# A change to a kernel

A Trainium2 kernel in raw Bass. Each change is traced through the code before it is run; then its result is given, and at the end why.

## The inputs

From the reference program:

~~~python
kernel_name = 'mk_gnn_preln_d1_gnn_r8_4cb004'
~~~

The reference program's inputs, by name, type and shape:

~~~text
x: float32 [6250, 96]
src: int32 [100000]
dst: int32 [100000]
edge_attr_4: float32 [100000, 4]
L0_gnn_W_node: float32 [96, 96]
L0_gnn_b_node: float32 [96]
L0_gnn_g_node: float32 [96]
L0_gnn_beta_node: float32 [96]
L0_gnn_W_edge: float32 [4, 96]
L0_gnn_b_edge: float32 [96]
L0_gnn_g_edge: float32 [96]
L0_gnn_beta_edge: float32 [96]
L0_gnn_W_msg: float32 [288, 96]
L0_gnn_b_msg: float32 [96]
L0_gnn_g_msg: float32 [96]
L0_gnn_beta_msg: float32 [96]
~~~

## The kernel

This version passes the check below. Parts that the changes do not touch are left out, as marked.

~~~python
import concourse.bass as bass
from concourse import mybir
from contextlib import ExitStack
N, E, C, EF = 6250, 100000, 96, 4
P = 128
TILE = P
TPG = 4
GROUP = TPG * TILE
NG = -(-E // GROUP)
NTILES = NG * TPG
LAST_EDGES = E - (NG - 1) * GROUP
LAST_TILES = -(-LAST_EDGES // TILE)
LAST_ROWS = LAST_EDGES - (LAST_TILES - 1) * TILE
EP = NG * GROUP
WIN = 96
NB = -(-(N + WIN) // P)
NP = NB * P
NQ = -(-NB // 4)
EPS = 1e-5
STACK = (("hi", "hi"), ("hi", "mid"), ("hi", "lo"), ("mid", "hi"), ("mid", "mid"), ("lo", "hi"))
EROWS = EF + 1
KROWS = len(STACK) * EROWS
TWIN = 30
REL_T, REL_G = KROWS, KROWS + 3
KX = KROWS + 6
ROWS, ROW_F = EP // 1024, 1024
ROW_LAST = E - (ROWS - 1) * ROW_F
SPLIT_F = EROWS * EP // P
OFF_N, OFF_F = 8, SPLIT_F // 8
REL_N = 2 * ROW_F // GROUP
BODY = 4
# ... lines 32 to 37 stand in the diff
RAW_CHUNK = 2
NODE_CHUNK = -(-N // LOOPS)
GEN_WINS = -(-N // WIN)
M1 = C + 1
RAMP_AT = P
WN_AT = RAMP_AT + WIN
# ... lines 44 to 50 stand in the diff
RAW_LOOPS = 3
P1_PEELED = Q_LOOPS + RAW_LOOPS
MLP_CHUNK = N // (P1_LOOPS + 1)
FAR = tuple(range(NG - BODY - 2, NG - BODY))
FAR_T = len(FAR) * TPG
FAR_BY_ACT = 88
# ... lines 57 to 64 stand in the diff
    p_table = nc.dram_tensor("p_table", (NP, C), fp32, kind="Internal").ap()
    q_table = nc.dram_tensor("q_table", (NP, C), fp32, kind="Internal").ap()
    x_stack = nc.dram_tensor("x_stack", (KX, EP), bf16, kind="Internal").ap()
    with ExitStack() as ctx:
        def sb(name, shape, dt=fp32):
            return ctx.enter_context(nc.sbuf_tensor(name, shape, dt))
        def sem(name):
            return ctx.enter_context(nc.semaphore(name))
        ring = sb("ring", [P, RING * TPG * C])
        splits_at = RING * TPG * C - -(-3 * SPLIT_F // 2)
        node_at = splits_at - NB * C
        splits_slot, node_slot = splits_at // (TPG * C), node_at // (TPG * C)
# ... lines 77 to 82 stand in the diff
        node_t, edge_f = big_b[0:C, :], big_b[:, 0:SPLIT_F]
        res = sb("res", [C, NODE_CHUNK])
        xs = sb("xs", [P, 4, 2 * GROUP], bf16)
        src_idx = sb("src_idx", [P, NTILES], i32)
        bases = sb("bases", [1, NG + NTILES], i32)
        row_base = sb("row_base", [ROWS, 10], i32)
        row_first = sb("row_first", [ROWS, 10])
        r_sb = sb("r_sb", [P, 2, 2 * GROUP])
        rel_sq = r_sb[0:ROWS, :, :]
        hm = sb("hm", [P, BODY, TPG, HW])
        rel_out = hm[:, :, :, :].rearrange("p j t w -> p (j t w)").bitcast(bf16)[0:ROWS, 0:6 * ROW_F].rearrange(
# ... lines 94 to 98 left out
        gram = sb("gram", [M1, M1])
        gen_i = sb("gen_i", [P, TPG], i32)
        far4 = sb("far4", [P, TPG])
        edge_st = sb("edge_st", [C, NG, 6])
        node_st = sb("node_st", [C, P1_LOOPS + 1, 6])
        ln_buf = sb("ln_buf", [P, 2, 6 * (NB + RAW * TPG)])
        ln_st = ln_buf[:, 0, :].rearrange("p (b s) -> p b s", s=6)
        ln_w = ln_buf[:, 1, :].rearrange("p (s b) -> p s b", s=6)
        far = ln_buf[:, :, :].rearrange("p a f -> p (a f)")[:, 0:FAR_T * C]
        ident_b = sb("ident_b", [P, P], bf16)
        ones = sb("ones", [P, 1])
        pk = sb("pk", [P, PACKED])
# ... lines 111 to 116 stand in the diff
        we_stack = sb("we_stack", [P, P], bf16)
        hot_coef = sb("hot_coef", [P, WIN], bf16)
        sc = sb("sc", [C, 16])
        t_col = sb("t_col", [C, M1])
        fold = sb("fold", [C, M1])
        diag = sb("diag", [C, C])
        s_diag = sb("s_diag", [M1, C])
        bad = sb("bad", [P, 12])
        flag = sb("flag", [1, 1], i32)
        ln_rstd, ln_mean, ln_shift = ln_w[:, 3, :], ln_w[:, 4, :], ln_w[:, 5, :]
        pa = ctx.enter_context(nc.psum_tensor("pa", [P, 2, 512], fp32))
        pb = ctx.enter_context(nc.psum_tensor("pb", [P, 2, 512], fp32))
        pc = ctx.enter_context(nc.psum_tensor("pc", [P, 2, 512], fp32))
        pd = ctx.enter_context(nc.psum_tensor("pd", [P, 2, 512], fp32))
        B_NODE, G_NODE, BT_NODE, G_EDGE, BT_EDGE, G_MSG, BT_MSG = range(7)
# ... lines 132 to 166 left out
        raw_done = [sem(f"raw_done{k}") for k in range(RAW // RAW_CHUNK)]
# ... lines 168 to 175 left out
        sqrt_asked = sem("sqrt_asked")
# ... lines 177 to 180 left out
        p1_lin = sem("p1_lin")
        p1_relu = sem("p1_relu")
        p1_stat = sem("p1_stat")
        main_ready = sem("main_ready")
# ... lines 185 to 190 stand in the diff
        edge_relu = sem("edge_relu")
        hot_lin = sem("hot_lin")
        hot_built = sem("hot_built")
        pre_summed = sem("pre_summed")
        pre_added = sem("pre_added")
        msg_relu = sem("msg_relu")
        win_summed = sem("win_summed")
        win_added = sem("win_added")
        gram_added = sem("gram_added")
# ... lines 200 to 215 left out
        fold_ready = sem("fold_ready")
# ... lines 217 to 226 left out
        def num(i, j):
            return i * BODY + j
        def exists(i, j):
            return not isinstance(i, int) or 0 <= num(i, j) < NG
        def wait(eng, s, value):
            if not isinstance(value, int) or value > 0:
                eng.wait_ge(s, value)
        def tiles(i, j):
            return LAST_TILES if isinstance(i, int) and num(i, j) == NG - 1 else TPG
        def passes(eng, body):
            body(0)
            with eng.Fori(1, LOOPS - 2) as i:
                body(i)
            body(LOOPS - 2)
            body(LOOPS - 1)
        assert MLP_CHUNK * (P1_LOOPS + 1) == N and NQ <= 4 * Q_LOOPS + 1
        assert RAW == 4 * RAW_LOOPS and N_RAW == N_RAW_EARLY + Q_LOOPS
        def p1_passes(eng, body, tail):
            for i in range(P1_PEELED):
                body(i)
            with eng.Fori(P1_PEELED, P1_LOOPS) as i:
# ... lines 248 to 254 stand in the diff
                return first + (early * h if h <= BACKLOG else early * BACKLOG + late)
            return range(due(g), due(g + 1)) if g < FAR[0] - BODY else ()
        def far_indices(engine, p):
            at_tile = FAR[0] * TPG
            _, at_node = nc.values_load_multi_w_load_instructions(
                src_idx[p:p + 1, at_tile:at_tile + FAR_T], [engine], min_val=0, max_val=N,
                skip_runtime_bounds_check_because="a node of an edge, below N by the kind of input")
            return at_node
        def p1_quads(i, k):
            if not isinstance(i, int) or i >= Q_LOOPS:
# ... lines 265 to 300 left out
        block = ctx.enter_context(nc.Block())
        @block.sync
        def _(sp):
            def stack_rows(k):
                rows = x_stack[k * EROWS:(k + 1) * EROWS, :].rearrange("r e -> (r e)")
                return rows.rearrange("(p f) -> p f", p=P)
            sp.dma_start(src_idx[:, 0:RAW * TPG], src_cols[:, 0:RAW * TPG]).then_inc(src_first, 16)
            for c in range(NB // LN_CHUNK):
                b0 = c * LN_CHUNK
                sp.dma_start(zn[:, b0:b0 + LN_CHUNK, :], x_nodes[:, b0:b0 + LN_CHUNK, :]).then_inc(x_in[c], 16)
            sp.wait_ge(zeroed, 1)
            sp.dma_start(big_a[C:P, :].rearrange("c (a b) -> c a b", b=NP // 10),
                         zeros[0:P - C, :].unsqueeze(1).to_broadcast([P - C, 10, NP // 10])).then_inc(h_zeroed, 16)
            sp.dma_start(edge_f, edge_rows).then_inc(edge_in, 16)
# ... lines 315 to 328 left out
            def load_p1(i, units=4):
                for k in range(units):
                    u = i * 4 + k
                    wait(sp, p1_lin, u - 3)
                    sp.dma_start(xs[0:KROWS, k, :], x_stack[0:KROWS, bass.ts(u, 2 * GROUP)]).then_inc(p1_x[k], 16)
# ... lines 334 to 338 left out
            def load_far(n):
# ... lines 340 to 343 left out
                sp.dma_start(far[p:p + 1, t * C:(t + 1) * C], p_table[bass.ds(far_nodes[t], 1), :]).then_inc(
# ... lines 345 to 359 left out
            sp.dma_start(agg[0:C, :].rearrange("c (a b) -> c a b", b=NP // 10),
                         zeros[0:C, :].unsqueeze(1).to_broadcast([C, 10, NP // 10])).then_inc(agg_zeroed, 16)
            sp.dma_start(agg[C:M1, :].rearrange("c (a b) -> c a b", b=NP // 16),
                         zeros[C:M1, 0:NP // 16].unsqueeze(1).to_broadcast([1, 16, NP // 16])).then_inc(agg_zeroed, 16)
            def load_res(i):
                wait(sp, node_added, i)
                n = node_cols(i)
                sp.dma_start(res[:, 0:n], x_t[:, bass.ds(i * NODE_CHUNK, n)]).then_inc(res_in, 16)
            sp.wait_ge(p1_lin, NG // 2)
# ... lines 369 to 373 left out
            with sp.If(outside < 1):
                for g in range(NG):
                    i, j = at(0, g)
                    if g % 2 == 0:
                        wait(sp, hot_lin, g - 2)
                        sp.dma_start(xs[0:KX, j // 2, :], x_stack[:, g * GROUP:(g + 2) * GROUP]).then_inc(
                            x_main[j // 2], 16)
                        _, at_node = nc.values_load_multi_w_load_instructions(
                            bases[0:1, NG + g * TPG:NG + (g + 2) * TPG], [mybir.EngineType.SP], min_val=0,
                            max_val=N - 1,
                            skip_runtime_bounds_check_because="a node of an edge, below N by the kind of input")
                    wait(sp, pre_summed, g - 3)
                    for t in range(tiles(0, g)):
                        sp.dma_start(w3q[M1:M1 + TWIN, j, t, :],
# ... lines 388 to 393 stand in the diff
                for k in range(len(FAR)):
                    sp.wait_ge(far_in[k], 16 * sum(n % FAR_T // TPG == k for n in range(FAR_P1)))
                with sp.Fori(0, NG) as g:
                    sp.wait_ge(gen_turn, g + 1)
                    sp.dma_start(xs[0:KX, 0, 0:GROUP], x_stack[:, bass.ds(g * GROUP, GROUP)]).then_inc(gen_x, 16)
                    sp.dma_start(gen_i[:, :], dst_cols[:, bass.ds(g * TPG, TPG)]).then_inc(gen_dst, 16)
                    sp.dma_start(src_idx[:, 0:TPG], src_cols[:, bass.ds(g * TPG, TPG)]).then_inc(gen_dst, 16)
                passes(sp, load_res)
# ... lines 402 to 404 left out
                    out_stored, 16)
            sp.wait_ge(out_stored, 16 * NQ)
        @block.gpsimd
        def _(pool):
# ... lines 409 to 415 stand in the diff
                    in_offset=bass.IndirectOffsetOnAxis(ap=idx, axis=0)).then_inc(done, 16)
            pool.wait_ge(src_first, 16)
            for g in range(RAW):
                gather(g, x_rows, raw_done[g // RAW_CHUNK])
            pool.sem_inc(gathered, RAW)
            pool.wait_ge(src_in, 16)
            pool.wait_ge(p_stored, 16 * NQ)
# ... lines 423 to 429 stand in the diff
                        if g == node_slot:
# ... lines 431 to 437 stand in the diff
                        pool.wait_ge(gather_done[m % 4], 64 * (m // 4) + 16 * tiles(0, by_pool[m]))
                        pool.sem_inc(gathered, 1)
            with pool.Else():
                pool.wait_ge(q_stored, 16 * NQ)
                pool.wait_ge(p_kept, NQ + RAW)
                with pool.Fori(0, NG) as g:
# ... lines 444 to 446 left out
                    for t in range(TPG):
                        row_gather(t, p_table, src_idx[:, t:t + 1], gen_rows)
                        row_gather(TPG + t, q_table, gen_i[:, t:t + 1], gen_rows)
        @block.scalar
        def _(act):
            act.dma_start(src_idx[:, RAW * TPG:NTILES], src_cols[:, RAW * TPG:NTILES]).then_inc(src_in, 16)
            act.dma_start(pk[:, :], packed).then_inc(consts_in, 16)
            act.dma_start(we5[:, :], w_edge).then_inc(we_in, 16)
            act.dma_start(dst_i, dst_rows).then_inc(dst_in, 16)
            act.dma_start(row_base[:, :], row_bases).then_inc(dst_in, 16)
            act.dma_start(bases[:, :], tile_bases).then_inc(dst_in, 16)
# ... lines 458 to 460 left out
            def keep_p(q):
                act.wait_ge(p_made, q + 1)
                nc.scalar.copy(rows_of(q).rearrange("p b c -> p (b c)"), pc[:, q % 2, 0:C * quad(q)]).then_inc(p_kept, 1)
            def split(s):
                act.wait_ge(split_step, 2 * s) if s else act.wait_ge(edge_in, 16)
                nc.scalar.copy(splits[:, s, :], edge_f).then_inc(split_step, 1)
# ... lines 467 to 478 left out
            for c in range(N_LN):
                rows, b0, n = ln_blocks(c)
                act.wait_ge(z_scales, c + 1)
                for b in range(ln_by_act(c)):
                    last = nc.scalar.activation(rows[:, b, :], rows[:, b, :], ACT.Identity,
                                                bias=ln_shift[:, b0 + b:b0 + b + 1],
                                                scale=ln_rstd[:, b0 + b:b0 + b + 1])
                last.then_inc(z_by_act, 1)
# ... lines 487 to 495 left out
            for k in range(2):
                nc.scalar.square(rel_sq[:, k, :], rel_out[:, 3 * k, :]).then_inc(rel_squared, 1)
                act.wait_ge(rel_squared, k + 1)
                nc.scalar.copy(rel_out[:, 3 * k + 1, :], rel_sq[:, k, :]).then_inc(rel_high, 1)
# ... lines 500 to 509 left out
            def p1_unit(i, k):
                u = i * 4 + k
                act.wait_ge(p1_lin, u + 1)
                wait(act, p1_stat, u - 1)
# ... lines 514 to 526 left out
            def p1_body(i, units=4):
# ... lines 528 to 530 left out
                nc.scalar.activation(node_t[:, bass.ds(i * MLP_CHUNK, MLP_CHUNK)], pd[0:C, 0, 0:MLP_CHUNK], ACT.Relu,
                                     bias=vec[:, B_NODE:B_NODE + 1]).then_inc(node_relu, 1)
            p1_passes(act, p1_body, lambda i: p1_body(i, P1_TAIL))
            act.wait_ge(sqrt_asked, 1)
            nc.scalar.sqrt(sc[:, 4:6], sc[:, 2:4]).then_inc(sqrt_done, 1)
# ... lines 536 to 538 left out
            with act.If(outside < 1):
                def keep_edges(i, j):
# ... lines 541 to 545 left out
                    wait(act, pre_summed, g - 1)
                    nc.scalar.activation(r_sb[:, j % 2, 0:n], pa[:, j % 2, 0:n], ACT.Relu).then_inc(edge_relu, 1)
                def keep_messages(i, j):
# ... lines 549 to 552 left out
                    wait(act, win_summed, g - 3)
                    act.wait_ge(pre_added, g + 1)
# ... lines 555 to 560 left out
                def load_far(n):
# ... lines 562 to 565 left out
                    act.dma_start(far[p:p + 1, t * C:(t + 1) * C], p_table[bass.ds(far_nodes[t], 1), :]).then_inc(
                        far_in[t // TPG], 16)
                far_nodes = None
                act.wait_ge(src_in, 16)
                for g in range(NG):
                    keep_edges(0, g + 2)
# ... lines 572 to 577 stand in the diff
                    nc.scalar.activation(r_sb[0:M1, 0, 0:GROUP], pa[0:M1, 0, :], ACT.Relu).then_inc(gen_relu, 1)
                    act.wait_ge(gen_pre, g + 1)
                    nc.scalar.activation(hm[:, 0, :, WIN:WIN + C],
                                         pc[:, 0, 0:TPG * C].rearrange("p (t c) -> p t c", c=C),
                                         ACT.Relu).then_inc(gen_msg, 1)
            act.wait_ge(sqrt_asked, 2)
            nc.scalar.sqrt(sc[:, 12:13], sc[:, 11:12]).then_inc(sqrt_done, 1)
        @block.tensor
        def _(pe):
            pe.wait_ge(consts_in, 16)
            def turn(q):
# ... lines 589 to 592 left out
                wait(pe, h_kept, q - 1 if q < NQ else q)
                for b in range(quad(q)):
                    last = nc.tensor.transpose(turned(q)[:, 128 * b:128 * b + 128], rows_of(q)[:, b, :], ident[:, :])
                last.then_inc(z_turned, 1)
            def table(q, w, made):
                for b in range(quad(q)):
                    last = nc.tensor.matmul(pc[:, q % 2, C * b:C * b + C], h_of(q)[:, 128 * b:128 * b + 128], w[:, :],
                                            start=True, stop=True)
                last.then_inc(made, 1)
            turn(0)
            pe.wait_ge(h_zeroed, 16)
            for q in range(NQ):
# ... lines 605 to 607 left out
                wait(pe, p_kept, q - 1)
                table(q, w1, p_made)
            pe.wait_ge(p_kept, NQ)
            def place(k, part):
                wait(pe, part_off, k - 1)
# ... lines 613 to 620 left out
            nc.tensor.matmul(pd[0:1, 0, 0:8], ones[:, :], bad[:, 4:12], start=True, stop=True).then_inc(bad_counted, 1)
# ... lines 622 to 629 left out
            def p1_unit(i, k):
                u = i * 4 + k
                pe.wait_ge(p1_x[k], i * 16 + 16)
                wait(pe, p1_relu, u - 1)
                for half in range(2):
                    last = nc.tensor.matmul((pa, pb)[k % 2][0:M1, half, :], we_stack[:, 0:M1],
                                            xs[:, k, half * GROUP:(half + 1) * GROUP], start=True, stop=True)
                last.then_inc(p1_lin, 1)
# ... lines 638 to 644 left out
                for q in p1_quads(i, k):
                    wait(pe, q_kept, q - 1)
                    table(q, w2, q_made)
            def p1_body(i, units=4):
                for k in range(units):
                    p1_unit(i, k)
                wait(pe, node_relu, i)
# ... lines 652 to 655 left out
            nc.tensor.matmul(pd[0:M1, 0, 0:C], t_col[:, :], w3[:, :], start=True, stop=True).then_inc(shift_made, 1)
            def keep_clock(n):
                for _ in range(n):
                    nc.tensor.matmul(pa[:, 1, :], ident_b[:, :], xs[:, 1, 0:GROUP], start=True, stop=True)
# ... lines 660 to 662 left out
            with pe.If(outside < 1):
                def edges(i, j):
# ... lines 665 to 667 left out
                    g, n = num(i, j), tiles(i, j)
                    if j % 2 == 0:
                        pe.wait_ge(x_main[j // 2], i * 16 + 16)
                    wait(pe, edge_relu, g - 1)
                    nc.tensor.matmul(pa[:, j % 2, 0:n * TILE], we_stack[:, :],
                                     xs[:, j // 2, j % 2 * GROUP:j % 2 * GROUP + n * TILE],
                                     start=True, stop=True).then_inc(edge_lin, 1)
                    wait(pe, hot_built, g - 1)
                    for t in range(n):
                        at_edge = j % 2 * GROUP + t * TILE
                        last = nc.tensor.matmul(pb[:, j % 2, t * WIN:(t + 1) * WIN],
                                                xs[:, j // 2, at_edge:at_edge + TILE], hot_coef[:, :],
                                                start=True, stop=True)
                    last.then_inc(hot_lin, 1)
                def products(i, j):
                    i, j = at(i, j)
                    if not exists(i, j):
                        return
                    g, n = num(i, j), tiles(i, j)
                    pe.wait_ge(edge_relu, g + 1)
                    pe.wait_ge(q_in[j], i * (16 * TPG) + 16 * n)
                    wait(pe, msg_relu, g - 1)
                    for t in range(n):
                        last = nc.tensor.matmul(pc[:, j % 2, t * C:(t + 1) * C], r_sb[:, j % 2, t * TILE:(t + 1) * TILE],
                                                w3q[:, j, t, :], start=True, stop=True)
                    last.then_inc(pre_summed, 1)
                def window_sum(i, j):
                    g, n = num(i, j), tiles(i, j)
                    pe.wait_ge(msg_relu, g + 1)
# ... lines 697 to 705 stand in the diff
                def fast(i):
                    for j in range(BODY):
                        edges(i, j + 2)
# ... lines 709 to 716 stand in the diff
                    pe.wait_ge(gen_x, g * 16 + 16)
                    nc.tensor.matmul(pa[0:M1, 0, :], we_stack[:, 0:M1], xs[:, 0, 0:GROUP],
                                     start=True, stop=True).then_inc(gen_lin, 1)
                    pe.wait_ge(gen_relu, g + 1)
                    for t in range(TPG):
                        last = nc.tensor.matmul(pc[:, 0, t * C:(t + 1) * C], r_sb[0:M1, 0, t * TILE:(t + 1) * TILE],
                                                w3q[0:M1, 0, 0, :], start=True, stop=True)
                    last.then_inc(gen_sum, 1)
                    pe.wait_ge(gen_msg, g + 1)
                    for t in range(TPG):
                        last = nc.tensor.matmul(pd[0:M1, 1, 0:M1], hm[:, 0, t, WIN:HW], hm[:, 0, t, WIN:HW],
                                                start=(t == 0), stop=(t == TPG - 1))
                    last.then_inc(gen_gram, 1)
                    with pe.Fori(0, GEN_WINS) as w:
                        pe.wait_ge(gen_hot, g * GEN_WINS + w + 1)
                        for t in range(TPG):
                            last = nc.tensor.matmul(pd[0:M1, 0, 0:WIN], hm[:, 0, t, WIN:HW], hm[:, 0, t, 0:WIN],
                                                    start=(t == 0), stop=(t == TPG - 1))
                        last.then_inc(gen_win, 1)
            keep_clock(W_SCALES)
            pe.wait_ge(fold_ready, 1)
            nc.tensor.transpose(pa[0:M1, 0, 0:C], fold[:, :], ident[0:C, 0:C]).then_inc(fold_turned, 1)
# ... lines 739 to 741 left out
            for q in range(NQ):
                wait(pe, out_ready, q - 3)
# ... lines 744 to 746 left out
        def _(dve):
            steps = [0]
            def link(ins):
                steps[0] += 1
                ins.then_inc(dve_step, 1)
                dve.wait_ge(dve_step, steps[0])
# ... lines 753 to 762 left out
            def ln_stats(c):
                rows, b0, n = ln_blocks(c)
# ... lines 765 to 768 left out
                for b in range(n):
                    last = V.bn_stats(ln_st[:, b0 + b, :], rows[:, b, :])
# ... lines 771 to 777 left out
                V.tensor_scalar(w[:, 2, :], w[:, 1, :], 1.0 / C, EPS, ALU.mult, ALU.add).then_inc(ln_var, 1)
                V.tensor_scalar(w[:, 4, :], w[:, 4, :], 0.5, None, ALU.mult)
            def ln_apply(c):
                rows, b0, n = ln_blocks(c)
# ... lines 782 to 784 left out
                if ln_by_act(c):
                    V.scalar_tensor_tensor(ln_shift[:, cols], ln_mean[:, cols], -1.0, ln_rstd[:, cols], ALU.mult,
                                           ALU.mult).then_inc(z_scales, 1)
                for b in range(ln_by_act(c), n):
                    last = V.tensor_scalar(rows[:, b, :], rows[:, b, :], ln_mean[:, b0 + b:b0 + b + 1],
                                           ln_rstd[:, b0 + b:b0 + b + 1], ALU.subtract, ALU.mult)
                last.then_inc(z_ready, 1)
            def take_off(s):
                for k in range(OFF_N):
# ... lines 794 to 796 left out
                    V.tensor_tensor(part, part, part_at(n)[:, 0:OFF_F], ALU.subtract).then_inc(part_off, 1)
# ... lines 798 to 806 left out
            V.tensor_copy(ident_b[:, :], ident[:, :]).then_inc(ident_ready, 1)
# ... lines 808 to 816 left out
            for k, (at_base, n_base) in enumerate(((0, 8), (8, 2))):
                n = ROW_F // n_base
                for b in range(n_base):
                    last = V.tensor_scalar(rel_out[:, 3 * k, b * n:(b + 1) * n], dst_i[:, b * n:(b + 1) * n],
# ... lines 821 to 823 left out
            for k, window in enumerate((TWIN, WIN)):
# ... lines 825 to 829 left out
                last = V.tensor_scalar(bad[:, 6:8] if k == 0 else bad[:, 10:12], bad[:, 2:4], 0.0, None, ALU.is_lt)
# ... lines 831 to 834 left out
            V.tensor_reduce(flag[0:1, 0:1], pd[0:1, 0, 0:8], AX, ALU.max).then_inc(flag_ready, 1)
            V.memset(w3q[:, :, :, :], 0.0)
            for k in range(REL_N):
                row = slice(k % 2 * GROUP, (k % 2 + 1) * GROUP)
                dve.wait_ge(part_placed, OFF_N + k + 1)
                V.tensor_tensor(rel_out[:, k // 2 * 3 + 2, row], rel_sq[:, k // 2, row], part_at(OFF_N + k)[0:ROWS, :],
                                ALU.subtract).then_inc(part_off, 1)
# ... lines 842 to 849 left out
            def p1_body(i, units=4):
                for k in range(units):
                    u = i * 4 + k
                    dve.wait_ge(p1_relu, u + 1)
                    for half in range(2):
                        n = LAST_EDGES if isinstance(i, int) and 2 * u + half == NG - 1 else GROUP
                        last = V.bn_stats(edge_st[:, bass.ds(u * 2 + half, 1), :].rearrange("c a s -> c (a s)"),
                                          r_sb[0:C, k % 2, half * GROUP:half * GROUP + n])
                    last.then_inc(p1_stat, 1)
# ... lines 859 to 864 left out
                V.bn_stats(node_st[:, bass.ds(i, 1), :].rearrange("c a s -> c (a s)"),
                           node_t[:, bass.ds(i * MLP_CHUNK, MLP_CHUNK)]).then_inc(node_stat, 1)
# ... lines 867 to 869 left out
            dve.wait_ge(p1_stat, NG // 2)
            link(V.bn_aggr(sc[:, 0:2], edge_st[:, :, :].rearrange("c g s -> c (g s)")))
            V.tensor_scalar(sc[:, 2:3], sc[:, 1:2], EPS, None, ALU.add)
            V.tensor_scalar(sc[:, 3:4], sc[:, 7:8], EPS, None, ALU.add).then_inc(sqrt_asked, 1)
# ... lines 874 to 881 left out
            V.tensor_tensor(t_col[:, C:M1], vec[:, BT_EDGE:BT_EDGE + 1], sc[:, 9:10],
                            ALU.subtract).then_inc(shift_ready, 1)
            link(V.tensor_tensor(sc[:, 14:15], vec[:, BT_NODE:BT_NODE + 1], sc[:, 13:14], ALU.subtract))
            V.memset(fold[:, :], 0.0)
            dve.wait_ge(agg_zeroed, 32)
            dve.wait_ge(rel_stored, 16 * 6)
            V.memset(hm[:, :, :, HW - 1:HW], 1.0)
            dve.wait_ge(p_kept, NQ + RAW)
            dve.wait_ge(shift_made, 1)
            V.tensor_tensor(w3q[C:M1, :, :, :].rearrange("p j t c -> p (j t) c"),
                            pd[C:M1, 0, 0:C].unsqueeze(1).to_broadcast([1, BODY * TPG, C]),
                            bm_row[C:M1, :].unsqueeze(1).to_broadcast([1, BODY * TPG, C]),
                            ALU.add).then_inc(main_ready, 1)
            def add_node(i):
                n = node_cols(i)
                part = node_t[:, bass.ds(i * NODE_CHUNK, n)]
# ... lines 898 to 904 stand in the diff
                    if not exists(i, j):
                        return
                    g, n = num(i, j), tiles(i, j)
                    dve.wait_ge(hot_lin, g + 1)
                    wait(dve, win_summed, g - 3)
                    V.tensor_scalar(hm[:, j, 0:n, 0:WIN], pb[:, j % 2, 0:n * WIN].rearrange("p (t w) -> p t w", w=WIN),
                                    0.0, None, ALU.max).then_inc(hot_built, 1)
                def add_gathered(i, j):
                    i, j = at(i, j)
                    if not exists(i, j):
# ... lines 915 to 951 stand in the diff
                    dve.wait_ge(gen_dst, g * 32 + 32)
                    V.tensor_copy(far4[:, :], gen_i[:, :]).then_inc(gen_step, 1)
                    dve.wait_ge(gen_sum, g + 1)
                    dve.wait_ge(gen_rows, g * (32 * TPG) + 32 * TPG)
                    per = GEN_WINS * 2 + 3
                    V.tensor_tensor(pc[:, 0, 0:TPG * C], pc[:, 0, 0:TPG * C], ring[:, 0:TPG * C],
                                    ALU.add).then_inc(gen_step, 1)
                    dve.wait_ge(gen_step, g * per + 2)
                    V.tensor_tensor(pc[:, 0, 0:TPG * C], pc[:, 0, 0:TPG * C], ring[:, TPG * C:2 * TPG * C],
                                    ALU.add).then_inc(gen_pre, 1)
                    dve.wait_ge(gen_gram, g + 1)
                    V.tensor_tensor(gram[:, :], gram[:, :], pd[0:M1, 1, 0:M1], ALU.add).then_inc(gen_step, 1)
                    with dve.Fori(0, GEN_WINS) as w:
                        V.tensor_tensor(hm[:, 0, :, 0:WIN], far4[:, :].unsqueeze(2).to_broadcast([P, TPG, WIN]),
                                        ramp[:, :].unsqueeze(1).to_broadcast([P, TPG, WIN]),
                                        ALU.is_equal).then_inc(gen_hot, 1)
                        dve.wait_ge(gen_win, g * GEN_WINS + w + 1)
                        V.tensor_scalar(far4[:, :], far4[:, :], -float(WIN), None, ALU.add).then_inc(gen_step, 1)
                        V.tensor_tensor(agg[:, bass.ds(w * WIN, WIN)], agg[:, bass.ds(w * WIN, WIN)],
                                        pd[0:M1, 0, 0:WIN], ALU.add).then_inc(gen_step, 1)
# ... lines 972 to 993 stand in the diff
            for q in range(NQ):
                dve.wait_ge(out_made, q + 1)
                part = node_t[:, 512 * q:512 * q + nodes(q)]
                V.scalar_tensor_tensor(part, out_bank(q), sc[:, 14:15], part, ALU.add,
                                       ALU.add).then_inc(out_ready, 1)
def kernel(**inputs):
    import numpy as _np
# ... lines 1001 to 1003 left out
    x, src, dst, ea = (_np.asarray(inputs[k]) for k in ("x", "src", "dst", "edge_attr_4"))
    w = {k[7:]: _np.asarray(v) for k, v in inputs.items() if k.startswith("L0_gnn_")}
    x_pad = _np.zeros((NP, C), x.dtype)
# ... lines 1007 to 1013 left out
    row_bases = _np.concatenate([dst_far[::TILE].reshape(ROWS, 8), dst_far[::GROUP].reshape(ROWS, 2)], axis=1)
    dst_zero = _np.zeros(EP, dst.dtype)
    dst_zero[:E] = dst
    bases = _np.concatenate([dst_zero[::GROUP], dst_zero[::TILE]])[None, :]
    rows = _np.zeros((EROWS, EP), ea.dtype)
    rows[0, :E] = 1.0
    rows[1:, :E] = ea.T
    packed = _np.zeros((P, PACKED), _np.float32)
    packed[:, 0:P] = _np.eye(P)
    packed[:, RAMP_AT:RAMP_AT + WIN] = _np.arange(WIN)
    for k, part in enumerate((w["W_node"], w["W_msg"][:C], w["W_msg"][C:2 * C], w["W_msg"][2 * C:])):
        packed[:C, WN_AT + k * C:WN_AT + (k + 1) * C] = part
# ... lines 1026 to 1031 stand in the diff
        packed[0, at:at + n] = 1 - w_at * w_at - low
        packed[EROWS, at:at + n] = low
        packed[rel, at:at + n] = 2 * w_at
        packed[rel + 1:rel + 3, at:at + n] = -1.0
    w_edge = _np.zeros((EROWS, M1), _np.float32)
    w_edge[0, :C] = w["b_edge"]
    w_edge[0, C] = 1.0
    w_edge[1:, :C] = w["W_edge"]
    arrays = {
        "x_rows": x,
# ... lines 1042 to 1047 stand in the diff
        "tile_bases": bases,
        "edge_rows": rows.reshape(P, SPLIT_F),
        "packed": packed,
        "w_edge": w_edge,
# ... lines 1052 to 1054 left out
    for name in list(arrays):
        a = arrays["in_" + name] = _np.ascontiguousarray(arrays.pop(name))
        args.append(nc.dram_tensor("in_" + name, a.shape, _mybir.dt.from_np(a.dtype), kind="ExternalInput").ap())
    args.append(nc.dram_tensor("out_t", (C, N), _mybir.dt.float32, kind="ExternalOutput").ap())
    graph_layer(nc, *args)
    r = _run(nc, [arrays], core_ids=[0])
    return _np.ascontiguousarray(r.results[0]["out_t"].T)
~~~

## The check

Each version is built for the chip and then run in the instruction-level simulator with its race detector on. The run must end, and the outputs must be finite and agree with the reference within bounds. A version can fail by a data race, a semaphore race, a deadlock, NaN or inf, wrong values, a read of memory that it has not written, or a refusal by the build. The simulator fills memory that was never written with NaN and refuses most reads of bytes that still belong to an earlier tile.

## Change 1, to the kernel above

~~~diff
--- before.py
+++ after.py
@@ -32,6 +32,7 @@
 LOOPS = NG // BODY
 RAW = 12
 RING = 60
+LATE = 29
 AHEAD = 3
 IDX_W = NTILES
 LN_CHUNK = 10
@@ -44,7 +45,8 @@
 BM_AT = WN_AT + 4 * C
 VEC_AT = BM_AT + C
 HOT_AT = VEC_AT + 7
-PACKED = HOT_AT + TWIN + WIN
+NODES_AT = HOT_AT + TWIN + WIN
+PACKED = NODES_AT + -(-N // P)
 P1_LOOPS = NG // 8
 P1_TAIL = NG % 8 // 2
 Q_LOOPS = 3
@@ -57,8 +59,18 @@
 BACKLOG = 110
 FAR_P1 = 9 * (P1_LOOPS - P1_PEELED - 1)
 HW = WIN + C + 1
+NN = -(-N // P)
+NEAR = tuple(range(FAR[0] - 4, FAR[0]))
+NEAR_T = len(NEAR) * TPG
+PART_AT, PART_GAP, PART_B = 63, 3, 5
+PARTS = -(-NN // PART_B)
+HOT_B = 7
+HOTS = NN // HOT_B
+HOT_BUFS = 4
+NEAR_AT, NEAR_GAP = 104, 5
+HOT_TURNS = (2, 2, 2, 1, 0)
 W_GATHER, W_SCALES, W_DIAG = (8, 4), 9, 2
-def graph_layer(nc, x_rows, x_nodes, x_t, src_cols, dst_cols, dst_rows, row_bases, tile_bases, edge_rows, packed, w_edge,
+def graph_layer(nc, x_rows, x_nodes, x_t, src_cols, src_near, dst_cols, dst_rows, row_bases, tile_bases, edge_rows, packed, w_edge,
                 out_t):
     fp32, bf16, i32 = mybir.dt.float32, mybir.dt.bfloat16, mybir.dt.int32
     ALU, ACT, AX = mybir.AluOpType, mybir.ActivationFunctionType, mybir.AxisListType.X
@@ -77,6 +89,16 @@
         zn = ring[:, node_at:splits_at].rearrange("p (b c) -> p b c", c=C)
         raw = ring[:, 0:RAW * TPG * C].rearrange("p (b c) -> p b c", c=C)
         splits = ring[:, splits_at:splits_at + 3 * SPLIT_F // 2].bitcast(bf16).rearrange("p (s f) -> p s f", s=3)
+        late = ring[:, LATE * TPG * C:RING * TPG * C]
+        parts = late[:, 0:NN * 3 * C // 2].bitcast(bf16).rearrange("p (b s c) -> p b s c", s=3, c=C)
+        stage = late[:, NN * 3 * C // 2:NN * 3 * C // 2 + NN * C].rearrange("p (b c) -> p b c", c=C)
+        near_at = NN * 3 * C // 2
+        hots = late[:, near_at:near_at + HOT_BUFS * HOT_B * P // 2].bitcast(bf16).rearrange(
+            "p (k b e) -> p k b e", k=HOT_BUFS, b=HOT_B)
+        near_at += HOT_BUFS * HOT_B * P // 2
+        near_src = late[:, near_at:near_at + 2 * GROUP].bitcast(i32).rearrange("p (k e) -> p k e", k=2)
+        near_at += 2 * GROUP
+        near = late[:, near_at:near_at + NEAR_T * C]
         big_a = sb("big_a", [P, NP])
         h_t, agg = big_a[:, :], big_a[0:M1, :]
         big_b = sb("big_b", [P, N])
@@ -111,6 +133,7 @@
         ident, ramp = pk[:, 0:P], pk[:, RAMP_AT:RAMP_AT + WIN]
         wn, w1, w2 = (pk[:, WN_AT + k * C:WN_AT + (k + 1) * C] for k in range(3))
         w3 = pk[0:C, WN_AT + 3 * C:WN_AT + 4 * C]
+        node_ids = pk[:, NODES_AT:NODES_AT + NN]
         bm_row, vec = pk[0:M1, BM_AT:BM_AT + C], pk[0:C, VEC_AT:VEC_AT + 7]
         we5 = sb("we5", [EROWS, M1])
         we_split = sb("we_split", [EROWS, 3, M1], bf16)
@@ -185,6 +208,16 @@
         gather_done = [sem(f"gather_done{k}") for k in range(4)]
         gathered = sem("gathered")
         far_in = [sem(f"far_in{k}") for k in range(len(FAR))]
+        stage_in = sem("stage_in")
+        high_made = sem("high_made")
+        high_off = sem("high_off")
+        mid_made = sem("mid_made")
+        low_made = sem("low_made")
+        near_src_in = [sem(f"near_src_in{k}") for k in range(2)]
+        near_placed = sem("near_placed")
+        near_hot = sem("near_hot")
+        near_used = sem("near_used")
+        near_made = sem("near_made")
         x_main = [sem(f"x_main{k}") for k in range(2)]
         q_in = [sem(f"q_in{k}") for k in range(4)]
         edge_lin = sem("edge_lin")
@@ -248,7 +281,32 @@
                 body(i)
             tail(P1_LOOPS)
         def far_before(g):
-            return sum(f <= g for f in FAR) if isinstance(g, int) else 0
+            return sum(f <= g for f in NEAR + FAR)
+        def slot(g):
+            return g if g < RING else (g - RING) % LATE
+        def pool_groups():
+            return [g for g in range(RAW, NG) if g not in NEAR + FAR]
+        def part_blocks(c):
+            return slice(c * PART_B, min((c + 1) * PART_B, NN))
+        def part_scratch(c):
+            n = min(PART_B, NN - c * PART_B)
+            return pd[:, 1, 0:n * C].rearrange("p (b c) -> p b c", c=C)
+        def part_step(g, step):
+            c, at_step = divmod(g - PART_AT, PART_GAP)
+            return [c] if 0 <= c < PARTS and at_step == step else []
+        def near_turns(g):
+            tile, turn = divmod(g - NEAR_AT, NEAR_GAP)
+            if not 0 <= tile < NEAR_T:
+                return []
+            first = tile * HOTS + sum(HOT_TURNS[:turn])
+            return list(range(first, first + HOT_TURNS[turn]))
+        def near_tile(g, turn):
+            tile, at_turn = divmod(g - NEAR_AT, NEAR_GAP)
+            return [tile] if 0 <= tile < NEAR_T and at_turn == turn % NEAR_GAP else []
+        def hot_at(n):
+            return hots[:, n % HOT_BUFS, :, :]
+        def sums_at(j):
+            return pd[0:M1, 0, j % 2 * 256:j % 2 * 256 + HW]
         def far_part(g, first, rows, early):
             def due(h):
                 late = (rows - first - early * BACKLOG) * (h - BACKLOG) // (FAR[0] - BODY - BACKLOG)
@@ -388,6 +446,16 @@
                                      q_table[bass.ds(at_node[g % 2 * TPG + t], TWIN), :]).then_inc(q_in[j], 16)
                     for n in far_part(g, FAR_P1, (P - FAR_BY_ACT) * FAR_T, 0):
                         load_far(n)
+                    if g == PART_AT - 1:
+                        sp.wait_ge(pre_added, RING)
+                        sp.dma_start(stage, p_table[0:NN * P, :].rearrange("(b p) c -> p b c", p=P)).then_inc(stage_in, 16)
+                    for tile in near_tile(g + 4, 0):
+                        if tile % TPG == 0:
+                            k = tile // TPG
+                            sp.wait_ge(low_made, PARTS)
+                            wait(sp, near_placed, (k - 1) * TPG)
+                            sp.dma_start(near_src[:, k % 2, :], src_near[k:k + 1, :].to_broadcast([P, GROUP])).then_inc(
+                                near_src_in[k % 2], 16)
                     if j == BODY - 1:
                         load_res(i)
             with sp.Else():
@@ -409,7 +477,7 @@
             def gather(g, table, done):
                 for t in range(tiles(0, g)):
                     tile = g * TPG + t
-                    row_gather(tile % (RING * TPG), table, src_idx[:, tile:tile + 1], done)
+                    row_gather(slot(g) * TPG + t, table, src_idx[:, tile:tile + 1], done)
             def row_gather(tile, table, idx, done):
                 nc.gpsimd.indirect_dma_start(
                     out=ring[:, tile * C:(tile + 1) * C], out_offset=None, in_=table,
@@ -423,7 +491,7 @@
             pool.wait_ge(flag_ready, 1)
             outside = pool.value_load(flag[0:1, 0:1], min_val=0, max_val=2 * P)
             with pool.If(outside < 1):
-                by_pool = [g for g in range(RAW, NG) if g not in FAR]
+                by_pool = pool_groups()
                 for n in range(len(by_pool) + AHEAD):
                     if n < len(by_pool):
                         g = by_pool[n]
@@ -431,7 +499,7 @@
                             pool.wait_ge(q_stored, 16 * NQ)
                         if g == splits_slot:
                             pool.wait_ge(stack_stored, 16 * len(STACK))
-                        wait(pool, pre_added, g + 1 - RING)
+                        wait(pool, pre_added, g + 1 - (RING if g < RING + LATE else LATE))
                         gather(g, p_table, gather_done[n % 4])
                     m = n - AHEAD
                     if m >= 0:
@@ -572,6 +640,19 @@
                     keep_messages(0, g + 1)
                     for n in far_part(g, 0, FAR_BY_ACT * FAR_T, 2):
                         load_far(n)
+                    for c in part_step(g, 0):
+                        act.wait_ge(stage_in, 16)
+                        nc.scalar.copy(parts[:, part_blocks(c), 0, :], stage[:, part_blocks(c), :]).then_inc(high_made, 1)
+                    for c in part_step(g, 1):
+                        act.wait_ge(high_off, c + 1)
+                        nc.scalar.copy(parts[:, part_blocks(c), 1, :], stage[:, part_blocks(c), :]).then_inc(mid_made, 1)
+                    for tile in near_tile(g + 2, 0):
+                        k = tile // TPG
+                        act.wait_ge(near_src_in[k % 2], 16 * (k // 2) + 16)
+                        wait(act, near_hot, (tile - 1) * HOTS)
+                        nc.scalar.copy(pb[:, tile % 2, TPG * WIN:TPG * WIN + TILE],
+                                       near_src[:, k % 2, tile % TPG * TILE:(tile % TPG + 1) * TILE]).then_inc(
+                                           near_placed, 1)
             with act.Else():
                 with act.Fori(0, NG) as g:
                     act.wait_ge(gen_lin, g + 1)
@@ -697,9 +778,20 @@
                     wait(pe, win_added, g - 1)
                     pe.wait_ge(hot_built, g + 1)
                     for t in range(n):
-                        last = nc.tensor.matmul(pd[0:M1, j % 2, 0:HW], hm[:, j, t, WIN:HW], hm[:, j, t, :],
+                        last = nc.tensor.matmul(sums_at(j), hm[:, j, t, WIN:HW], hm[:, j, t, :],
                                                 start=(t == 0), stop=(t == n - 1))
                     last.then_inc(win_summed, 1)
+                def gather_near(n):
+                    tile, at_hot = divmod(n, HOTS)
+                    pe.wait_ge(near_hot, n + 1)
+                    if at_hot == 0:
+                        wait(pe, near_made, tile)
+                    for b in range(HOT_B):
+                        block = at_hot * HOT_B + b
+                        last = nc.tensor.matmul(pd[:, 1, 0:3 * C], hot_at(n)[:, b, :],
+                                                parts[:, block, :, :].rearrange("p s c -> p (s c)"),
+                                                start=(block == 0), stop=(block == NN - 1))
+                    last.then_inc(near_used, 1)
                 edges(0, 0)
                 edges(0, 1)
                 products(0, 0)
@@ -709,8 +801,11 @@
                         products(i, j + 1)
                         if isinstance(i, int) and num(i, j) >= NG - 2:
                             keep_clock(W_GATHER[num(i, j) - (NG - 2)])
+                        for n in near_turns(num(i, j)):
+                            gather_near(n)
                         window_sum(i, j)
-                passes(pe, fast)
+                for i in range(LOOPS):
+                    fast(i)
             with pe.Else():
                 with pe.Fori(0, NG) as g:
                     pe.wait_ge(gen_turn, g + 1)
@@ -898,7 +993,15 @@
                 dve.wait_ge(res_in, i * 16 + 16)
                 V.scalar_tensor_tensor(part, part, sc[:, 10:11], res[:, 0:n], ALU.mult,
                                        ALU.add).then_inc(node_added, 1)
+            def message_scales():
+                V.tensor_tensor(diag[:, :], gram[0:C, 0:C], ident[0:C, 0:C], ALU.mult)
+                link(V.tensor_scalar(sc[:, 0:1], gram[0:C, C:M1], -1.0 / E, None, ALU.mult))
+                V.tensor_tensor(sc[:, 2:3], sc[:, 0:1], sc[:, 0:1], ALU.mult)
+                link(V.tensor_reduce(sc[:, 1:2], diag[:, :], AX, ALU.add))
+                link(V.scalar_tensor_tensor(sc[:, 3:4], sc[:, 1:2], 1.0 / E, sc[:, 2:3], ALU.mult, ALU.subtract))
+                V.tensor_scalar(sc[:, 11:12], sc[:, 3:4], 0.0, EPS, ALU.max, ALU.add).then_inc(sqrt_asked, 1)
             outside = dve.value_load(flag[0:1, 0:1], min_val=0, max_val=2 * P)
+            links_before = steps[0]
             with dve.If(outside < 1):
                 def build_hot(i, j):
                     i, j = at(i, j)
@@ -915,37 +1018,74 @@
                         return
                     g, n = num(i, j), tiles(i, j) * C
                     dve.wait_ge(pre_summed, g + 1)
-                    if isinstance(g, int) and g in FAR:
+                    if g in NEAR:
+                        dve.wait_ge(near_made, (g - NEAR[0] + 1) * TPG)
+                        rows = near[:, (g - NEAR[0]) * (TPG * C):(g - NEAR[0] + 1) * (TPG * C)]
+                    elif g in FAR:
                         dve.wait_ge(far_in[g - FAR[0]], 16 * P * TPG)
                         rows = far[:, (g - FAR[0]) * (TPG * C):(g - FAR[0] + 1) * (TPG * C)]
                     else:
                         dve.wait_ge(gathered, g + 1 - far_before(g))
-                        rows = ring[:, bass.ds((g % RING) * (TPG * C), n)]
+                        rows = ring[:, slot(g) * (TPG * C):slot(g) * (TPG * C) + n]
                     V.tensor_tensor(pc[:, j % 2, 0:n], pc[:, j % 2, 0:n], rows, ALU.add).then_inc(pre_added, 1)
                 def add_sums(i, j, base):
                     g, n = num(i, j), tiles(i, j)
                     dve.wait_ge(win_summed, g + 1)
                     wait(dve, gram_added, g)
-                    V.tensor_tensor(gram[:, :], gram[:, :], pd[0:M1, j % 2, WIN:HW], ALU.add).then_inc(gram_added, 1)
+                    V.tensor_tensor(gram[:, :], gram[:, :], sums_at(j)[:, WIN:HW], ALU.add).then_inc(gram_added, 1)
+                    if isinstance(g, int) and g == NG - 1:
+                        dve.wait_ge(gram_added, NG)
+                        message_scales()
                     wait(dve, win_added, g)
-                    V.tensor_tensor(agg[:, bass.ds(base, WIN)], agg[:, bass.ds(base, WIN)], pd[0:M1, j % 2, 0:WIN],
+                    V.tensor_tensor(agg[:, bass.ds(base, WIN)], agg[:, bass.ds(base, WIN)], sums_at(j)[:, 0:WIN],
                                     ALU.add).then_inc(win_added, 1)
                 for j in range(2):
                     build_hot(0, j)
                 add_gathered(0, 0)
+                def near_parts(g):
+                    for c in part_step(g, 1):
+                        dve.wait_ge(high_made, c + 1)
+                        link(V.tensor_copy(part_scratch(c), parts[:, part_blocks(c), 0, :]))
+                        V.tensor_tensor(stage[:, part_blocks(c), :], stage[:, part_blocks(c), :], part_scratch(c),
+                                        ALU.subtract).then_inc(high_off, 1)
+                    for c in part_step(g, 2):
+                        dve.wait_ge(mid_made, c + 1)
+                        link(V.tensor_copy(part_scratch(c), parts[:, part_blocks(c), 1, :]))
+                        V.tensor_tensor(parts[:, part_blocks(c), 2, :], stage[:, part_blocks(c), :], part_scratch(c),
+                                        ALU.subtract).then_inc(low_made, 1)
+                def near_sum(g):
+                    for tile in near_tile(g, -1):
+                        dve.wait_ge(near_used, (tile + 1) * HOTS)
+                        V.tensor_reduce(near[:, tile * C:(tile + 1) * C],
+                                        pd[:, 1, 0:3 * C].rearrange("p (s c) -> p c s", s=3), AX, ALU.add).then_inc(
+                                            near_made, 1)
+                def near_hots(g):
+                    for n in near_turns(g):
+                        tile, at_hot = divmod(n, HOTS)
+                        dve.wait_ge(near_placed, tile + 1)
+                        wait(dve, near_used, n + 1 - HOT_BUFS)
+                        V.tensor_tensor(hot_at(n), pb[:, tile % 2, TPG * WIN:TPG * WIN + TILE].unsqueeze(1)
+                                        .to_broadcast([P, HOT_B, TILE]),
+                                        node_ids[:, at_hot * HOT_B:(at_hot + 1) * HOT_B].unsqueeze(2)
+                                        .to_broadcast([P, HOT_B, TILE]), ALU.is_equal).then_inc(near_hot, 1)
                 def fast(i):
                     for j in range(BODY):
+                        near_parts(num(i, j))
+                        near_sum(num(i, j))
                         base = dve.value_load(bases[0:1, bass.ds(num(i, j), 1)], min_val=0, max_val=N - 1)
                         build_hot(i, j + 2)
                         add_gathered(i, j + 1)
+                        near_hots(num(i, j) + 1)
                         add_sums(i, j, base)
                         if j == 1:
                             add_node(i)
-                passes(dve, fast)
+                for i in range(LOOPS):
+                    fast(i)
                 dve.wait_ge(gram_added, NG)
                 dve.wait_ge(win_added, NG)
                 dve.sem_inc(messages_done, 1)
             with dve.Else():
+                steps[0] = links_before
                 dve.wait_ge(src_in, 16)
                 dve.sem_inc(gen_turn, 1)
                 with dve.Fori(0, NG) as g:
@@ -972,22 +1112,15 @@
                         dve.wait_ge(gen_step, g * per + w * 2 + 5)
                     V.memset(flag[0:1, 0:1], 0).then_inc(gen_turn, 1)
                 dve.wait_ge(gen_turn, NG + 1)
+                message_scales()
                 passes(dve, add_node)
                 dve.sem_inc(messages_done, 1)
-            link(V.tensor_tensor(diag[:, :], gram[0:C, 0:C], ident[0:C, 0:C], ALU.mult))
-            link(V.tensor_reduce(sc[:, 1:2], diag[:, :], AX, ALU.add))
-            V.tensor_scalar(sc[:, 0:1], gram[0:C, C:M1], 1.0 / E, None, ALU.mult)
-            link(V.tensor_scalar(sc[:, 1:2], sc[:, 1:2], 1.0 / E, None, ALU.mult))
-            link(V.tensor_tensor(sc[:, 2:3], sc[:, 0:1], sc[:, 0:1], ALU.mult))
-            link(V.tensor_tensor(sc[:, 3:4], sc[:, 1:2], sc[:, 2:3], ALU.subtract))
-            V.tensor_scalar(sc[:, 11:12], sc[:, 3:4], 0.0, EPS, ALU.max, ALU.add).then_inc(sqrt_asked, 1)
             dve.wait_ge(sqrt_done, 2)
             link(V.reciprocal(sc[:, 12:13], sc[:, 12:13]))
             link(V.tensor_tensor(sc[:, 8:9], sc[:, 12:13], vec[:, G_MSG:G_MSG + 1], ALU.mult))
             V.tensor_scalar(fold[:, 0:C], ident[0:C, 0:C], sc[:, 8:9], None, ALU.mult)
-            link(V.tensor_tensor(sc[:, 9:10], sc[:, 0:1], sc[:, 8:9], ALU.mult))
-            V.tensor_tensor(fold[:, C:M1], vec[:, BT_MSG:BT_MSG + 1], sc[:, 9:10],
-                            ALU.subtract).then_inc(fold_ready, 1)
+            V.scalar_tensor_tensor(fold[:, C:M1], sc[:, 8:9], sc[:, 0:1], vec[:, BT_MSG:BT_MSG + 1], ALU.mult,
+                                   ALU.add).then_inc(fold_ready, 1)
             dve.wait_ge(fold_turned, 1)
             V.tensor_copy(s_diag[:, :], pa[0:M1, 0, 0:C]).then_inc(diag_kept, 1)
             dve.wait_ge(node_added, LOOPS)
@@ -1026,6 +1159,7 @@
     packed[C, BM_AT:BM_AT + C] = w["b_msg"]
     for k, name in enumerate(("b_node", "g_node", "beta_node", "g_edge", "beta_edge", "g_msg", "beta_msg")):
         packed[:C, VEC_AT + k] = w[name]
+    packed[:, NODES_AT:NODES_AT + NN] = _np.arange(NN * P).reshape(NN, P).T
     for at, rel, n in ((HOT_AT, REL_T, TWIN), (HOT_AT + TWIN, REL_G, WIN)):
         w_at = _np.arange(n)
         low = (1 - w_at * w_at) % 64
@@ -1042,6 +1176,7 @@
         "x_nodes": x_pad.reshape(NB, P, C).transpose(1, 0, 2),
         "x_t": x.T,
         "src_cols": src_pad.reshape(IDX_W, TILE).T,
+        "src_near": src[NEAR[0] * GROUP:(NEAR[-1] + 1) * GROUP].reshape(len(NEAR), GROUP),
         "dst_cols": dst_pad.reshape(NTILES, TILE).T,
         "dst_rows": dst_far.reshape(ROWS, ROW_F),
         "row_bases": row_bases,
~~~

### Trace

1. Hunks in order.
- Constants: `LATE = 29`, `PACKED` gains 49 columns, and the near tables appear. With NG = 196: FAR = 190..191, NEAR = 186..189, NN = 49, PARTS = 10, HOTS = 7, NEAR_T = 16.
- Ring: `late` covers slots 29..59 and is carved into `parts`, `stage`, `hots`, `near_src`, `near`. `node_ids` joins `pk`.
- Ten new names of semaphores.
- Helpers: `far_before`, `slot`, `part_step`, `near_turns`, `near_tile`, and `sums_at` (pd bank 0, columns 0 or 256).
- SP: stage load at g = 62, near_src loads.
- Pool: `slot(g)`, and a new reuse wait.
- ACT: bf16 part copies, and a copy into spare columns of pb.
- PE: window sums move to pd bank 0, `gather_near` takes pd bank 1, loops unroll.
- DVE: near rows in `add_gathered`, `near_parts`, `near_sum`, `near_hots`, `message_scales` inside both branches, `steps[0] = links_before` at Else, a shorter tail.
- Host: `node_ids` and `src_near`.

2. Does the carving fit? `late` has 31·384 = 11904 columns. `parts` takes 49·288/2 = 7056 and `stage` 4704, ending at 11760. Over `stage`: `hots` 7056..8848, `near_src` to 9872, `near` to 11408. All inside. The overlay of `stage` begins with near_src, whose DMA follows `sp.wait_ge(low_made, PARTS)`; the last read of `stage` is the op that increments low_made, so this order holds. The growth of `pk` is 196 bytes a partition; left-out lines prevent a full sum.

3. Is a ring slot overwritten early? Groups 0..59 use their own slots; group 60 takes slot 0 and waits pre_added ≥ 1; group 88 takes slot 28 and waits 29; group 89 takes slot 0 again and waits `g + 1 - LATE` = 61, which is group 60 consumed. Group 192 takes slot 132 % 29 = 16, last held by 163, and waits 164. Slots 29..59 are never refilled after group 59, and the stage load waits `pre_added, RING` = 60. For gathered, group 192 waits 193 − 6 = 187, and it is the 187th group gathered. These counts agree.

4. Part pipeline. Part c is cast at g = 63+3c, has its high part taken off at 64+3c and its low made at 65+3c; c = 9 ends at 92. ACT waits stage_in, DVE waits high_made, ACT waits high_off, DVE waits mid_made. The scratch is fp32 in pd bank 1, and each subtract has one PSUM input, which the Trainium skill's PSUM page allows. Bank 1 has no window sums now, and the first near matmul there comes at g = 104. Each of the two DVE steps contains one `link(...)`: 20 calls over ten parts.

5. Near pipeline, first, middle and last tile. Tile 0: source load at g = 100, ACT copy at 102, DVE hots in iterations 103..106, PE in 104..107, sum at 108. Tile 7: load belongs to k = 1 (g = 120), copy at 137, sum at 143. Tile 15: copy at 177, PE turns 179..182, sum at 183, before group 186 reads `near`. Hot n waits near_used ≥ n − 3, which guards four buffers. `gather_near` waits `near_made, tile` before overwriting the sum. For k = 2 the source buffer waits near_placed ≥ 4. No cycle shows: each of these waits points to an earlier iteration of its peer. The int32 source becomes fp32 in PSUM, compared with ids b·128+p, which match `stage` rows. Padding rows reach 6271 of a table of 6400, and their one-hots are zero.

6. Does moving both window sums into bank 0 need more order? `wait(pe, win_added, g - 1)` lets PE start group g while DVE still reads group g−1. The other wait, msg_relu ≥ g+1, depends on `add_gathered(g)`, which DVE issues before `add_sums(g-1)`. hot_built refers to still earlier work. Hence PE may write columns 256.. of bank 0 while DVE reads columns 0.. of it, in the same quadrants. Before, the parity selected different banks. The PSUM page says such disjoint-column accesses by two engines collide. The bytes do not overlap, and `start` clears only bits, so values survive in a byte-level view; as a bank conflict it stands open.

7. Same question for pb. ACT writes `pb[:, tile % 2, TPG * WIN:TPG * WIN + TILE]`, columns 384..511, waiting on near_src_in and near_hot only. PE writes hot products into columns 0..383 of the same banks, paced by hot_built, and DVE reads them in `build_hot`. Nothing printed orders ACT's copy with either. This is a second open bank conflict.

8. `message_scales`: values. sc0 = −mean, sc2 = mean², sc1 = sum of squares, sc3 = sc1/E − sc2. The fold computes sc8·(−mean) + beta, as before. At g = 195 it follows `dve.wait_ge(gram_added, NG)`. sqrt_asked reaches 2 in either branch. The arithmetic holds.

9. Link counting across the If. `link` does `steps[0] += 1`, increments dve_step at run time and waits for the Python count. Let L be `links_before`. While building the fast branch the count goes to L + 20 (step 4) + 3 (message_scales) = L + 23. Then Else executes `steps[0] = links_before`, and its own message_scales takes the count to L + 3; the Fori has no link. Nothing after the Else restores 23. Thus the tail is built with waits L+4, L+5 and so on, whichever branch ran.

10. Run that tail on the fast path. dve_step is L + 23 already. `link(V.reciprocal(sc[:, 12:13], ...))` should hold until its own increment, number L + 24, but waits for L + 4, which is met at once. Next, `V.tensor_tensor(sc[:, 8:9], sc[:, 12:13], ...)` reads sc12 with no effective wait on the reciprocal. Its own link waits L + 5, also met, so `fold[:, 0:C]` and `fold[:, C:M1]` read sc8 without waiting for it. Could another wait cover these? `dve.wait_ge(sqrt_done, 2)` precedes the reciprocal, and no wait on a newer value lies between the three ops.

11. Does DVE order alone suffice? The Trainium skill's VectorE page says the drain does not make a same-engine read-after-write safe, and reports a [P,1] statistic read stale as the next op's scalar operand without a semaphore. sc8 is exactly such a scalar operand in the fold. So the dependency is unordered on every schedule of the fast path. The slow branch, with actual L + 3, would have been counted correctly; the fast path pays for its 20 extra links.

12. Weighing. Ring reuse, near gathering and the statistic close. The stale link thresholds are certain wherever the fast path runs: write and read of sc12, then of sc8, without order. The shared pd and pb banks are possible conflicts earlier in time and are of the same kind. Values may still come out right in a simulated run, so an ordering report is the likelier first symptom than wrong numbers. Nothing points to a hang, since too-low thresholds only release early. The forecast is a data race.

Verdict before the run: it fails with a data race (chance of passing: 9 in 100).

### Result

The version failed with a data race.

~~~text
PsumBankConflict: PSUM bank conflict (core 0): DVE READ(pd) and the earlier PE WRITE(pd) both use PSUM bank 6, partitions 0-31, and nothing orders them: the earlier instruction is PE instruction #528 and engine DVE is only synchronized with PE instructions through #516.
Prior Instruction I-18894 :  PE Matmult out=[dt.float32@pd_set+256:[[1024, 97], [1, 193]]] in=[dt.float32@hm_set+1158:[[3088, 128], [1, 193]], dt.float32@hm_set+1254:[[3088, 128], [1, 97]]] start_tensor_calc=False stop_tensor_calc=False tile_size=(128, 128) tile_position=(0, 0) 
Current Instruction I-24755 : DVE TensorTensor wait:S[win_summed]>=1 out=[dt.float32@gram_set:[[97, 97], [1, 97]]] in=[dt.float32@gram_set:[[97, 97], [1, 97]], dt.float32@pd_set+96:[[1024, 97], [1, 97]]] op=AluOpType.add  update:S[gram_added]++1
~~~

## Trying a fix

Step 6: PE #528 writes group 1 at `pd_set+256` while DVE, synchronized through #516, reads group 0 at `pd_set+96`, both in bank 6; PE must wait for the previous group's `win_added`. Steps 7 and 9 name `pb` sharing and stale link counts, mended too.

~~~diff
--- before.py
+++ after.py
@@ -100,4 +100,6 @@
         near_at += 2 * GROUP
         near = late[:, near_at:near_at + NEAR_T * C]
+        near_at += NEAR_T * C
+        near_ids = late[:, near_at:near_at + 2 * TILE].rearrange("p (k e) -> p k e", k=2)
         big_a = sb("big_a", [P, NP])
         h_t, agg = big_a[:, :], big_a[0:M1, :]
@@ -651,5 +653,5 @@
                         act.wait_ge(near_src_in[k % 2], 16 * (k // 2) + 16)
                         wait(act, near_hot, (tile - 1) * HOTS)
-                        nc.scalar.copy(pb[:, tile % 2, TPG * WIN:TPG * WIN + TILE],
+                        nc.scalar.copy(near_ids[:, tile % 2, :],
                                        near_src[:, k % 2, tile % TPG * TILE:(tile % TPG + 1) * TILE]).then_inc(
                                            near_placed, 1)
@@ -776,5 +778,5 @@
                     g, n = num(i, j), tiles(i, j)
                     pe.wait_ge(msg_relu, g + 1)
-                    wait(pe, win_added, g - 1)
+                    wait(pe, win_added, g)
                     pe.wait_ge(hot_built, g + 1)
                     for t in range(n):
@@ -1065,5 +1067,5 @@
                         dve.wait_ge(near_placed, tile + 1)
                         wait(dve, near_used, n + 1 - HOT_BUFS)
-                        V.tensor_tensor(hot_at(n), pb[:, tile % 2, TPG * WIN:TPG * WIN + TILE].unsqueeze(1)
+                        V.tensor_tensor(hot_at(n), near_ids[:, tile % 2, :].unsqueeze(1)
                                         .to_broadcast([P, HOT_B, TILE]),
                                         node_ids[:, at_hot * HOT_B:(at_hot + 1) * HOT_B].unsqueeze(2)
@@ -1086,5 +1088,5 @@
                 dve.sem_inc(messages_done, 1)
             with dve.Else():
-                steps[0] = links_before
+                links_fast, steps[0] = steps[0], links_before
                 dve.wait_ge(src_in, 16)
                 dve.sem_inc(gen_turn, 1)
@@ -1114,4 +1116,6 @@
                 dve.wait_ge(gen_turn, NG + 1)
                 message_scales()
+                dve.sem_inc(dve_step, links_fast - steps[0])
+                steps[0] = links_fast
                 passes(dve, add_node)
                 dve.sem_inc(messages_done, 1)
~~~

PE now starts group g after both reads of g−1; DVE issues those before needing window g, so no cycle. `near_ids` ends at column 11664 of 11904, over `stage`, written only after `low_made`; `near_hot` guards its two buffers. The Else branch adds 20 to `dve_step`, so both branches reach the tail at L + 23. Left-out orders around bank 7 and a further hidden fault remain the main risk; a pass is likelier. Chance of passing: 77 in 100.

The patched version passed the check.

The pass confirms that waiting for `win_added` of the previous group cures the reported conflict. PE gives up its overlap with DVE's adds of that group, and the near copy its place in PSUM. The `near_ids` and link hunks were not tested alone, and this check, which took the fast branch, did not execute the Else increment. Not run on a chip.

## Why change 1 failed

By the Trainium skill's PSUM page, two engines collide in one bank and quadrant even at disjoint columns. Before the change, the index `j % 2` gave adjacent groups different banks, which made a lag of `g - 1` sufficient. The change puts the sums of adjacent groups into one bank through `sums_at` and leaves that wait as it was. By that page a chip would be harmed if the accesses coincide, because colliding reads return wrong data.

The trace in hindsight. The forecast of a data race was right. Step 6 found the reported pair but left it "open", and the verdict in step 12 leaned first on the link counts, a different and later fault.

Step 12 is false in "The shared pd and pb banks are possible conflicts" as to pd: that pair is unordered for every group from 1 on, as certain as the links, and is met long before the tail.

The link thresholds of steps 9 to 11 and the pb conflict of step 7 fit the code, but no run shows either. The patched version has neither: the ids lie in SBUF as `near_ids`, and both branches reach the tail at the same count.

Step 7 is false in "Nothing printed orders ACT's copy with either" as to the reads in `build_hot`. `act.wait_ge(pre_added, g + 1)` in `keep_messages` puts the earlier reads of that bank before the copy, and the wait on `near_placed` in `near_hots` puts the later ones after it. PE's next hot products into that bank have no printed wait that orders them after the copy. The reads of the ids in `near_hots`, which step 7 does not mention, were not all ordered with PE's hot products into that bank either.

To carry over. When a change packs two alternating PSUM buffers from separate banks into one bank, recheck every wait whose lag of one group relied on separate banks, and count conflicts by bank and quadrant, not by column.
